# A change to a kernel

A Trainium2 kernel in raw Bass for eight cores. Each change is traced through the code before it is run; then its result is given, and at the end why.

## The inputs

From the reference program:

~~~python
kernel_name = 'mk_cond_resid_d1_seqx_r2_7c2c72'
_drawn_inputs = setup_inputs
def setup_inputs(seed: int=0):
    np.random.seed(seed)
    _w = jnp.asarray
    def _rec_inputs():
        import jax
        import jax.numpy as jnp
        _rk = jax.random.key(seed)
        x = 7.22e-05 + 1 * jax.random.normal(jax.random.fold_in(_rk, 1), (32, 512, 512), jnp.float32)
        _lenS = 512 - jax.random.randint(jax.random.fold_in(_rk, 7), (32,), 0, max(1, 512 // 4) + 1, jnp.int32)
        _lenS2 = 512 - jax.random.randint(jax.random.fold_in(_rk, 8), (32,), 0, max(1, 512 // 4) + 1, jnp.int32)
        cond_512 = 0.0061147 + 1.02565 * jax.random.normal(jax.random.fold_in(_rk, 11), (32, 256), jnp.float32)
        return (x, cond_512)
    x, cond_512 = _rec_inputs()
    def _L0_cond_setup():
        import jax, jax.numpy as jnp
        import numpy as np
        import math
        HEAD_NUM = 16
        EPS = 1e-08
        def modulated_linear(x, s, aff_w, aff_b, w, b):
            style = s @ aff_w.T + aff_b
            w_mod = w[None, :, :] * style[:, None, :]
            demod = jax.lax.rsqrt(jnp.sum(w_mod * w_mod, axis=2) + EPS)
            w_mod = w_mod * demod[:, :, None]
            return jnp.einsum('bni,boi->bno', x, w_mod) + b
        key = jax.random.key(seed)
        ks = jax.random.split(key, 6)
        B, N, F, S = (8, 512, 512, 256)
        return {'x': jax.random.normal(ks[0], (B, N, F), dtype=jnp.float32), 's': jax.random.normal(ks[1], (B, S), dtype=jnp.float32), 'k_aff_w': jax.random.normal(ks[2], (F, S), dtype=jnp.float32) * 0.02, 'k_aff_b': jnp.ones((F,), dtype=jnp.float32), 'k_w': jax.random.normal(ks[3], (F, F), dtype=jnp.float32) * 0.02, 'k_b': jnp.zeros((F,), dtype=jnp.float32), 'o_aff_w': jax.random.normal(ks[4], (F, S), dtype=jnp.float32) * 0.02, 'o_aff_b': jnp.ones((F,), dtype=jnp.float32), 'o_w': jax.random.normal(ks[5], (F, F), dtype=jnp.float32) * 0.02, 'o_b': jnp.zeros((F,), dtype=jnp.float32)}
    _L0_cond_all = _L0_cond_setup()
    _L0_cond_in = {k: v for k, v in _L0_cond_all.items() if k in ('k_aff_w', 'k_aff_b', 'k_w', 'k_b', 'o_aff_w', 'o_aff_b', 'o_w', 'o_b')}
    del _L0_cond_all
    return {'x': x, 'cond_512': cond_512, 'L0_cond_k_aff_w': _L0_cond_in['k_aff_w'], 'L0_cond_k_aff_b': _L0_cond_in['k_aff_b'], 'L0_cond_k_w': _L0_cond_in['k_w'], 'L0_cond_k_b': _L0_cond_in['k_b'], 'L0_cond_o_aff_w': _L0_cond_in['o_aff_w'], 'L0_cond_o_aff_b': _L0_cond_in['o_aff_b'], 'L0_cond_o_w': _L0_cond_in['o_w'], 'L0_cond_o_b': _L0_cond_in['o_b']}
def setup_inputs(seed=0):
    import zlib
    import numpy as np
    out = dict(_drawn_inputs(seed))
    spreads = {'L0_cond_k_aff_b': (1.0, 0.2),
     'L0_cond_k_b': (0.0, 0.1),
     'L0_cond_o_aff_b': (1.0, 0.2),
     'L0_cond_o_b': (0.0, 0.1)}
    factors = {}
    for name, (base, spread) in spreads.items():
        noise = np.random.default_rng([zlib.crc32(name.encode()), seed]).standard_normal(out[name].shape)
        drawn = base * np.exp(spread * noise) if base else spread * noise
        out[name] = jnp.asarray(drawn.astype(out[name].dtype))
    for name, factor in factors.items():
        out[name] = (out[name] * factor).astype(out[name].dtype)
    return out
~~~

## The kernel

This version passes the check below. Parts that the changes do not touch are left out, as marked.

~~~python
from contextlib import ExitStack
import concourse.bass as bass
from concourse import mybir
from concourse.alu_op_type import AluOpType as ALU
F32 = mybir.dt.float32
F32R = mybir.dt.float32r
ACT = mybir.ActivationFunctionType
AX_X = mybir.AxisListType.X
P = 128
CORES = 8
B = 32 // CORES
N, F, S = 512, 512, 256
H, D = 16, 32
C = F // P
SC = S // P
HC = H // C
G = N // P
Q = 4
QT = P // Q
PAIRS = QT // 2
OCT = QT // 8
BLK = 2 * H
NQ = B * Q
SCALE = float(D) ** -0.5
EPS = 1e-8
DMA = 16
AFF_BK, AFF_BO, BIAS_O = (C * n for n in range(3))
BIAS_K = 3 * C
COND = BIAS_K + H
PAIR_MASK = COND + SC * 32
PART = PAIR_MASK + 2
IDENT = PART + B
CONSTS = IDENT + P
HALF = P // 2
ITEMS = [("k", b, c, None) for b in range(B) for c in range(C)]
ITEMS += [("o", b, c, None) for b in range(B - 1) for c in range(C)]
ITEMS += [("o", B - 1, c, half) for half in range(2) for c in range(C)]
FIRST_O = B * C
LAST_O = FIRST_O + (B - 1) * C
ROUNDS = NQ // 2
FILLS = [[5, 6, 7], [8, 9], [10, 11], [12, 13], [14, 15, 16], [17, 18, 19], [20, 21, 22], [23, 24, 25]]
AFTER = FILLS[-1][-1] + 1
SPLITS = {3: 0, 5: 1}
def in_other_bank(p):
    return 2 <= p < C or p >= AFTER and (p - AFTER) % 4 >= 2
def in_front(p):
    return max((o for o in range(p) if (in_other_bank(o), o % 2) == (in_other_bank(p), p % 2)), default=None)
def place_of(c, hh):
    return C * hh + c
def build(nc, x, consts_in, turn_in, k_aff_t, k_w_t, o_aff_t, o_w_t, out):
# ... lines 51 to 53 left out
    with ExitStack() as ctx:
        def sb(name, shape, dtype=F32):
            return ctx.enter_context(nc.sbuf_tensor(name, shape, dtype))
        consts = sb("consts", [P, CONSTS])
# ... lines 58 to 65 left out
        demod_k = sb("demod_k", [P, H, B])
# ... lines 67 to 69 left out
        small = sb("small", [P, 1])
        xs = sb("xs", [P, B, C, N])
        split = sb("split", [P, 2, 2, C, N], F32R)
        kt = sb("kt", [P, 2, P, H])
        kd = sb("kd", [P, G, 2 * PAIRS, BLK])
        vs = sb("vs", [P, Q * OCT, P])
        ex = sb("ex", [P, 2, 512])
# ... lines 77 to 90 left out
        oc_last = oc[:, :, :, :].rearrange("p g c t -> p (g c t)").rearrange("p (s g c t) -> p s g c t", s=2, g=G, c=C)
        ident = consts[:, IDENT:IDENT + P]
        cond = consts[:, COND:COND + SC * 32].rearrange("p (k b) -> p k b", k=SC)
        part = consts[:, PART:PART + B]
        pair_mask = consts[:, PAIR_MASK:PAIR_MASK + 2]
        names = """
            consts_loaded turn_loaded aff_o_loaded wo_loaded zeroed
            style_k_ps style_o_ps var_k_ps turned_k_ps var_o_ps wk_squared wo_squared wo_hi wo_lo
            padded parts_ps parts_out factors_k factors_o root_k root_o split_hi split_lo proj_ps
            wk_act wk_pool half_ps kt_act kt_dve kd_dve kd_act kd_landed s_ps v_ps
            max_ready shifted exp_ready sum_ready inv_ready inv_masked
            prob_ready turned pt_act pt_dve pt_pool vs_ready av_ps ot_ready x_biased o_out stored""".split()
        s = {name: ctx.enter_context(nc.semaphore(name)) for name in names}
        def sems(name, count):
            return [ctx.enter_context(nc.semaphore(f"{name}{n}")) for n in range(count)]
        aff_k_loaded = sems("aff_k_loaded", 2)
        wk_loaded = sems("wk_loaded", C)
        x0_loaded = sems("x0_loaded", C)
        x_loaded = sems("x_loaded", B)
        oc_landed = sems("oc_landed", B + 1)
        oc_pool = sems("oc_pool", B + 1)
        def bank_pair(name):
            return ctx.enter_context(nc.psum_tensor(name, [P, 2, 512], F32))
        ps_p = bank_pair("ps_p")
        ps_s = bank_pair("ps_s")
        ps_v = bank_pair("ps_v")
        ps_a = bank_pair("ps_a")
        REGROUP = [(hh, g) for g in range(G) for hh in range(HC)]
        OF_POOL = [hg for n, hg in enumerate(REGROUP) if n in (3, 6, 9, 11, 13, 15)]
        OF_SP = [hg for hg in REGROUP if hg not in OF_POOL]
        def by_group(tile):
            return tile.rearrange("p (g t) -> p g t", g=G)
        def half_of(tile, half):
            return by_group(tile)[:, :, HALF * half:HALF * half + HALF]
        def kd_dma(eng, r, g):
            rows, slot, k = slice(32 * g, 32 * g + 32), 2 * r // Q % 2, 2 * r % Q
            return eng.dma_start(kd[rows, g, :, :].rearrange("p n f -> p (n f)"),
                                 kt[rows, slot, QT * k:QT * k + 2 * QT, :].rearrange("p t h -> p (t h)"))
        def oc_dma(eng, b, hh, g):
            return eng.dma_start(oc[32 * hh:32 * hh + 32, g, :, :], ot[32 * g:32 * g + 32, b % 2, HC * hh:HC * hh + HC, :])
        def oc_last_dma(eng, half, hh, g):
            return eng.dma_start(oc_last[32 * hh:32 * hh + 32, half, g, :, :],
                                 ot_last[32 * g:32 * g + 32, half, HC * hh:HC * hh + HC, :])
        def operand(b, i, half):
            return oc[:, :, i, :] if half is None else oc_last[:, half, :, i, :]
        def bank_of(p):
            return (ps_a if in_other_bank(p) else ps_p)[:, p % 2, :]
        def late_bank(p):
            return (ps_v if p < 2 else ps_s)[:, p % 2, :]
        block = ctx.enter_context(nc.Block())
        @block.sync
        def _(sp):
            def load():
                affine = k_aff_t.rearrange("(k p) i -> p k i", p=P)
                sp.dma_start(aff_k[:, :, 0:F // 2], affine[:, :, 0:F // 2]).then_inc(aff_k_loaded[0], DMA)
                sp.dma_start(consts[:, :], consts_in).then_inc(s["consts_loaded"], DMA)
                for c in range(2):
                    sp.dma_start(wk[:, c, :], wk_v[c]).then_inc(wk_loaded[c], DMA)
                    sp.dma_start(xs[:, 0, c, :], x_v[0, c]).then_inc(x0_loaded[c], DMA)
                sp.dma_start(aff_k[:, :, F // 2:F], affine[:, :, F // 2:F]).then_inc(aff_k_loaded[1], DMA)
                for c in range(2, C):
                    sp.dma_start(wk[:, c, :], wk_v[c]).then_inc(wk_loaded[c], DMA)
                for c in range(2, C):
                    sp.dma_start(xs[:, 0, c, :], x_v[0, c]).then_inc(x0_loaded[c], DMA)
                sp.dma_start(to_group[:, :, :], turn_in).then_inc(s["turn_loaded"], DMA)
                sp.wait_ge(s["half_ps"], 2)
                sp.dma_start(xs[:, 1, :, :], x_v[1].rearrange("c p n -> p c n")).then_inc(x_loaded[1], DMA)
                sp.wait_ge(s["proj_ps"], 1)
                sp.dma_start(wo_t[:, :, :], o_w_t.rearrange("(c p) o -> p c o", p=P)).then_inc(s["wo_loaded"], DMA)
                sp.dma_start(aff_o[:, :, :], o_aff_t.rearrange("(k p) i -> p k i", p=P)).then_inc(s["aff_o_loaded"], DMA)
            def load_x(b):
                sp.dma_start(xs[:, b, :, :], x_v[b].rearrange("c p n -> p c n")).then_inc(x_loaded[b], DMA)
            def diagonal(r):
                sp.wait_ge(s["kt_act"], C * (2 * r // Q) + C)
                if r == 1:
                    sp.wait_ge(s["kt_dve"], C)
                sp.wait_ge(s["s_ps"], 2 * r)
                for g in range(G):
                    kd_dma(sp, r, g).then_inc(s["kd_landed"], DMA)
            def regroup_out(b):
                sp.wait_ge(s["ot_ready"], Q * b + Q)
                if b == 0:
                    sp.wait_ge(s["wo_lo"], C)
                    sp.wait_ge(s["wo_squared"], C)
                else:
                    sp.wait_ge(s["split_lo"], C * b)
                for hh, g in OF_SP:
                    oc_dma(sp, b, hh, g).then_inc(oc_landed[b], DMA)
            def regroup_last(half):
                sp.wait_ge(s["ot_ready"], NQ - 2 + 2 * half)
                if half == 0:
                    sp.wait_ge(s["split_lo"], C * (B - 1))
                for hh, g in OF_SP:
                    oc_last_dma(sp, half, hh, g).then_inc(oc_landed[B - 1 + half], DMA)
            def store(b, c):
                done = C * b + c + 1 if b < B - 1 else C * B + c + 1
                sp.wait_ge(s["o_out"], done)
                sp.dma_start(out_v[b, c], xs[:, b, c, :]).then_inc(s["stored"], DMA)
            load()
            sp.wait_ge(s["s_ps"], 1)
            load_x(2)
            diagonal(1)
# ... lines 193 to 208 left out
            store(1, C - 1)
            regroup_last(1)
            for b in range(2, B):
                for c in range(C):
                    store(b, c)
            sp.wait_ge(s["stored"], B * C * DMA)
        @block.tensor
        def _(pe):
            def warm_up(bank, count):
                pe.wait_ge(s["padded"], 1)
                zeros = ex[:, 0, 0:2 * P]
                for _ in range(count):
                    nc.tensor.matmul(bank[:, 0:2 * P], zeros[:, 0:P], zeros, start=True, stop=True)
            def style_k(bank, half):
                if half == 0:
                    pe.wait_ge(s["consts_loaded"], DMA)
                pe.wait_ge(aff_k_loaded[half], DMA)
                for c in range(2 * half, 2 * half + 2):
                    for k in range(SC):
                        last = nc.tensor.matmul(bank[:, B * c:B * c + B], aff_k[:, k, P * c:P * c + P],
                                                cond[:, k, 0:B], start=(k == 0), stop=(k == SC - 1))
                last.then_inc(s["style_k_ps"], 1)
            def style_o(bank):
                pe.wait_ge(s["aff_o_loaded"], DMA)
                for c in range(C):
                    for k in range(SC):
                        last = nc.tensor.matmul(bank[:, B * c:B * c + B], aff_o[:, k, P * c:P * c + P],
                                                cond[:, k, 0:B], start=(k == 0), stop=(k == SC - 1))
                last.then_inc(s["style_o_ps"], 1)
            def partial_rows(bank, chunks, columns, rows):
                for k in range(chunks):
                    last = nc.tensor.matmul(bank[32 * k:32 * k + 32, :], columns[:, k, :], rows[:, k, :],
                                            start=True, stop=True)
                last.then_inc(s["parts_ps"], 1)
            def sum_parts(n, chunks, rows, bank, done):
                pe.wait_ge(s["parts_out"], n)
                used = slice(0, 32 * chunks)
                for c in range(C):
                    last = nc.tensor.matmul(bank[:, B * c:B * c + B], rows[used, P * c:P * c + P], part[used, :],
                                            start=True, stop=True)
                last.then_inc(s[done], 1)
            def turn_variance(bank):
                pe.wait_ge(s["turn_loaded"], DMA)
                pe.wait_ge(s["factors_k"], 5)
                for hh in range(HC):
                    last = nc.tensor.matmul(bank[:, C * B * hh:C * B * hh + C * B], to_group[:, hh, :],
                                            var_k[:, :, :].rearrange("p c b -> p (c b)"), start=True, stop=True)
                last.then_inc(s["turned_k_ps"], 1)
            def bank_free(p):
                o = in_front(p)
                if p in (AFTER + 2, AFTER + 3):
                    pe.wait_ge(s["ot_ready"], NQ - 2 + p % 2 + 1)
                elif o < FIRST_O:
                    pe.wait_ge(s["kt_act"], o + 1)
                else:
                    pe.wait_ge(s["o_out"], o - FIRST_O + 1)
            def keys(p):
                _, b, c, _ = ITEMS[p]
                bank = bank_of(p)
                bank_free(p)
                if c == 0:
                    pe.wait_ge(s["wk_pool"], C * b)
                    pe.wait_ge(x_loaded[b], DMA)
                for hh in range(HC):
                    for i in range(C):
                        for g in range(G):
                            last = nc.tensor.matmul(bank[32 * g:32 * g + 32, P * hh:P * hh + P],
                                                    wk_of[:, b % 2, i, P * c + D * hh:P * c + D * hh + D],
                                                    xs[:, b, i, P * g:P * g + P], start=(i == 0), stop=(i == C - 1))
                last.then_inc(s["proj_ps"], 1)
            def first_keys(p, half):
                bank = bank_of(p) if half == 0 else late_bank(p)
                for hh in range(HC):
                    for i in range(2 * half, 2 * half + 2):
                        if p == 0 and hh == 0:
                            pe.wait_ge(s["wk_act"], i + 1)
                            pe.wait_ge(x0_loaded[i], DMA)
                        for g in range(G):
                            last = nc.tensor.matmul(bank[32 * g:32 * g + 32, P * hh:P * hh + P],
                                                    wk_of[:, 0, i, P * p + D * hh:P * p + D * hh + D],
                                                    xs[:, 0, i, P * g:P * g + P], start=(i % 2 == 0), stop=(i % 2 == 1))
                last.then_inc(s["half_ps" if half == 0 else "proj_ps"], 1)
            def outputs(p):
                _, b, c, half = ITEMS[p]
                bank = bank_of(p)
                if half is not None:
                    bank = bank[:, 0:G * HALF]
                operands = C * b + (C if half else 0)
                bank_free(p)
                for i in range(C):
                    if c == 0:
                        pe.wait_ge(s["split_lo"], operands + i + 1)
                        if b == 0:
                            pe.wait_ge(s["wo_lo"], i + 1)
                    for a, d in ((0, 0), (0, 1), (1, 0)):
                        moving = split[:, b % 2, d, i, :]
                        if half is not None:
                            moving = half_of(moving, half)
                        last = nc.tensor.matmul(bank, wo[:, a, i, P * c:P * c + P], moving,
                                                start=(i == 0 and a == d), stop=(i == C - 1 and a == 1))
                last.then_inc(s["proj_ps"], 1)
            def projection(p):
                if p < FIRST_O:
                    keys(p)
                else:
                    outputs(p)
            def scores(q):
                b, k = divmod(q, Q)
                if q < 2:
                    pe.wait_ge(s[("kd_dve", "kd_act")[q]], 1)
                else:
                    pe.wait_ge(s["kd_landed"], q // 2 * G * DMA)
                if q >= 2:
                    pe.wait_ge(s["shifted"], q - 1)
                for u in range(OCT):
                    for pair in range(4):
                        tok = QT * k + 8 * u + 2 * pair
                        last = nc.tensor.matmul(
                            ps_s[32 * pair:32 * pair + 32, q % 2, P * u:P * u + P],
                            kt[:, b % 2, tok:tok + 2, :].rearrange("p t h -> p (t h)"),
                            kd[:, :, PAIRS * (q % 2) + 4 * u + pair, :], start=True, stop=True)
                last.then_inc(s["s_ps"], 1)
            def values(q):
                b, k = divmod(q, Q)
                if q >= 2:
                    pe.wait_ge(s["vs_ready"], q - 1)
                for u in range(OCT):
                    tok = QT * k + 8 * u
                    last = nc.tensor.transpose(ps_v[:, q % 2, P * u:P * u + P],
                                               kt[:, b % 2, tok:tok + 8, :].rearrange("p t h -> p (t h)"), ident)
                last.then_inc(s["v_ps"], 1)
            def attention(q):
                k = q % Q
# ... lines 342 to 348 left out
                    pe.wait_ge(s["factors_o"], 3)
                for u in range(OCT):
                    for g in range(G):
                        last = nc.tensor.matmul(ps_a[32 * g:32 * g + 32, q % 2, P * u:P * u + P],
                                                vs[:, OCT * k + u, 32 * g:32 * g + 32], pt[:, q % 2, g, u, :],
                                                start=True, stop=True)
                last.then_inc(s["av_ps"], 1)
            warm_up(ps_s[:, 1, :], 7)
            style_k(ps_v[:, 0, :], 0)
            warm_up(ps_s[:, 1, :], 16)
            first_keys(0, 0)
            style_k(ps_v[:, 0, :], 1)
            first_keys(1, 0)
            pe.wait_ge(s["factors_k"], 4)
            pe.wait_ge(s["wk_squared"], C)
            partial_rows(ps_v[:, 1, :], C, style_sq[:, 0, :, :], wk_sq)
            first_keys(2, 0)
            sum_parts(1, C, ex[:, 0, :], ps_s[:, 0, :], "var_k_ps")
            first_keys(3, 0)
            turn_variance(ps_s[:, 1, :])
            first_keys(0, 1)
            first_keys(1, 1)
            first_keys(2, 1)
            pe.wait_ge(s["factors_k"], 9)
            first_keys(3, 1)
            keys(C)
            for r in range(ROUNDS):
                scores(2 * r)
                scores(2 * r + 1)
                values(2 * r)
                values(2 * r + 1)
                if r == 0:
                    style_o(ps_a[:, 0, :])
                    projection(FILLS[0][0])
# ... lines 383 to 399 left out
        def _(act):
            def wo_high(i):
                nc.scalar.activation(wo[:, 0, i, :], wo_t[:, i, :], ACT.Copy).then_inc(s["wo_hi"], 1)
            def scale_wk(i):
                act.wait_ge(wk_loaded[i], DMA)
                act.wait_ge(s["factors_k"], 1 + i // 2 * 2)
                nc.scalar.activation(wk_of[:, 0, i, :], wk[:, i, :], ACT.Copy,
                                     scale=style[:, 0, i, 0:1]).then_inc(s["wk_act"], 1)
            def split_high(b, i, half=None):
                dst = split[:, b % 2, 0, i, :]
                dst = by_group(dst) if half is None else half_of(dst, half)
                nc.scalar.activation(dst, operand(b, i, half), ACT.Copy,
                                     scale=style[:, 1, i, b:b + 1]).then_inc(s["split_hi"], 1)
            def slot_free(b):
                if b >= 2:
                    act.wait_ge(s["proj_ps"], FIRST_O + C * (b - 1))
            def split_out(b, i):
                if i == 0:
                    slot_free(b)
                    act.wait_ge(oc_landed[b], len(OF_SP) * DMA)
                    act.wait_ge(oc_pool[b], len(OF_POOL) * DMA)
                split_high(b, i)
            def split_last_out(half):
                b = B - 1
                if half == 0:
                    slot_free(b)
                act.wait_ge(oc_landed[b + half], len(OF_SP) * DMA)
                act.wait_ge(oc_pool[b + half], len(OF_POOL) * DMA)
                for i in range(C):
                    split_high(b, i, half)
            def keys_out(p):
                _, b, c, _ = ITEMS[p]
                if b == 0:
                    act.wait_ge(s["half_ps"], p + 1)
                else:
                    act.wait_ge(s["proj_ps"], p + 1)
                if b >= 2:
                    act.wait_ge(s["v_ps"], Q * (b - 1))
                for hh in range(HC):
                    n = place_of(c, hh)
                    last = nc.scalar.activation(kt[:, b % 2, :, n], bank_of(p)[:, P * hh:P * hh + P], ACT.Identity,
                                                bias=consts[:, BIAS_K + n:BIAS_K + n + 1],
                                                scale=demod_k[:, n, b:b + 1])
                last.then_inc(s["kt_act"], 1)
            def first_diagonal(q):
                act.wait_ge(s["zeroed"], 1)
                act.wait_ge(s["kt_dve"], C)
                for g in range(G):
                    rows = slice(32 * g, 32 * g + 32)
                    last = nc.scalar.activation(
                        kd[rows, g, PAIRS * q:PAIRS * q + PAIRS, :],
                        kt[rows, 0, QT * q:QT * q + QT, :].rearrange("p t h -> p (t h)").rearrange(
                            "p (n f) -> p n f", n=PAIRS), ACT.Copy)
                last.then_inc(s["kd_act"], 1)
            def load_sqrt():
                act.wait_ge(s["padded"], 1)
                nc.scalar.activation(small[:, :], ex[:, 0, 0:1], ACT.Sqrt)
            def load_exp():
                nc.scalar.activation(small[:, :], consts[:, BIAS_O:BIAS_O + 1], ACT.Exp)
            def parts_out(n, bank, rows):
                act.wait_ge(s["parts_ps"], n)
                nc.scalar.activation(rows, bank, ACT.Copy).then_inc(s["parts_out"], 1)
            def exps(q):
                act.wait_ge(s["shifted"], q + 1)
                nc.scalar.activation(ex[:, q % 2, :], ex[:, q % 2, :], ACT.Exp, scale=SCALE).then_inc(s["exp_ready"], 1)
            def spread(q):
                act.wait_ge(s["turned"], q + 1)
                if q == 0:
                    act.wait_ge(s["zeroed"], 2)
                if q >= 2:
                    act.wait_ge(s["av_ps"], q - 1)
                for pair in range(2):
                    rows = slice(32 * pair, 32 * pair + 32)
                    last = nc.scalar.activation(
                        pt[rows, q % 2, :, :, 32 * pair:32 * pair + 32].rearrange("p g u f -> p u g f"),
                        turned[rows, q % 2, :].rearrange("p (u g f) -> p u g f", u=OCT, g=G), ACT.Copy)
                last.then_inc(s["pt_act"], 1)
            def values_out(q):
                k = q % Q
                act.wait_ge(s["v_ps"], q + 1)
                if q >= Q:
                    act.wait_ge(s["av_ps"], q - Q + 1)
                nc.scalar.activation(vs[:, OCT * k:OCT * k + OCT, :],
                                     ps_v[:, q % 2, :].rearrange("p (u f) -> p u f", u=OCT),
                                     ACT.Copy).then_inc(s["vs_ready"], 1)
            def attention_out(q):
                b, k = divmod(q, Q)
                act.wait_ge(s["av_ps"], q + 1)
                if k == 0 and b >= 2:
                    act.wait_ge(oc_landed[b - 2], len(OF_SP) * DMA)
                    act.wait_ge(oc_pool[b - 2], len(OF_POOL) * DMA)
                if b < B - 1:
                    dst = ot[:, b % 2, :, QT * k:QT * k + QT]
# ... lines 493 to 497 left out
            load_sqrt()
            act.wait_ge(s["consts_loaded"], DMA)
            for i in range(C):
                scale_wk(i)
            parts_out(1, ps_v[:, 1, :], ex[:, 0, :])
            act.wait_ge(s["turned_k_ps"], 1)
            nc.scalar.activation(root_of_k[:, :, :].rearrange("p h b -> p (h b)"), ps_s[:, 1, 0:H * B],
                                 ACT.Sqrt).then_inc(s["root_k"], 1)
            load_exp()
            act.wait_ge(s["factors_k"], 9)
            for p in range(C):
                keys_out(p)
            first_diagonal(1)
            keys_out(C)
            for r in range(ROUNDS):
                q0, q1 = 2 * r, 2 * r + 1
                exps(q0)
                exps(q1)
                values_out(q0)
                values_out(q1)
# ... lines 518 to 529 left out
                if r == 1:
                    act.wait_ge(s["factors_o"], 3)
                    nc.scalar.activation(root_of_o[:, :, :], var_o[:, :, :], ACT.Sqrt).then_inc(s["root_o"], 1)
                    load_exp()
                if r in SPLITS:
# ... lines 535 to 539 left out
                if r == 0:
                    act.wait_ge(s["wo_loaded"], DMA)
                    for i in range(C):
                        wo_high(i)
# ... lines 544 to 548 left out
        def _(dve):
            def wo_low(i):
                dve.wait_ge(s["wo_hi"], i + 1)
                nc.vector.tensor_tensor(wo[:, 1, i, :], wo_t[:, i, :], wo[:, 0, i, :].bitcast(F32),
                                        ALU.subtract).then_inc(s["wo_lo"], 1)
            def split_low(b, i, half=None):
                high, low = split[:, b % 2, 0, i, :], split[:, b % 2, 1, i, :]
                high, low = (by_group(t) if half is None else half_of(t, half) for t in (high, low))
                dve.wait_ge(s["split_hi"], C * b + (C if half else 0) + i + 1)
                nc.vector.scalar_tensor_tensor(out=low, in0=operand(b, i, half), scalar=style[:, 1, i, b:b + 1],
                                               in1=high.bitcast(F32),
                                               op0=ALU.mult, op1=ALU.subtract).then_inc(s["split_lo"], 1)
            def styles(m, bank, chunks, done, n):
                bias = consts[:, (AFF_BK, AFF_BO)[m]:(AFF_BK, AFF_BO)[m] + C]
                cols = slice(B * chunks.start, B * chunks.stop)
                nc.vector.tensor_tensor(style[:, m, chunks, :], bank[:, cols].rearrange("p (c b) -> p c b", b=B),
                                        bias[:, chunks].unsqueeze(2).to_broadcast([P, chunks.stop - chunks.start, B]),
                                        ALU.add).then_inc(s[done], 1)
                dve.wait_ge(s[done], n)
                nc.vector.tensor_tensor(style_sq[:, m, chunks, 0:B], style[:, m, chunks, :], style[:, m, chunks, :],
                                        ALU.mult).then_inc(s[done], 1)
            def add_eps(var, bank, ready, done):
                dve.wait_ge(s[ready], 1)
                nc.vector.tensor_scalar(var, bank[:, 0:C * B].rearrange("p (c b) -> p c b", c=C),
                                        EPS, None, ALU.add).then_inc(s[done], 1)
            def inverse_root(var, tmp, res, root, done, n):
                dve.wait_ge(s[root], 1)
                nc.vector.reciprocal(res, tmp).then_inc(s[done], 1)
                dve.wait_ge(s[done], n + 1)
                nc.vector.tensor_tensor(tmp, res, res, ALU.mult).then_inc(s[done], 1)
                dve.wait_ge(s[done], n + 2)
                nc.vector.scalar_tensor_tensor(out=tmp, in0=tmp, scalar=-0.5, in1=var,
                                               op0=ALU.mult, op1=ALU.mult).then_inc(s[done], 1)
                dve.wait_ge(s[done], n + 3)
                nc.vector.scalar_tensor_tensor(out=res, in0=tmp, scalar=1.5, in1=res,
                                               op0=ALU.add, op1=ALU.mult).then_inc(s[done], 1)
            def first_keys_out(p):
                _, b, c, _ = ITEMS[p]
                dve.wait_ge(s["proj_ps"], p + 1)
                dve.wait_ge(s["kt_act"], p + 1)
                for hh in range(HC):
                    n = place_of(c, hh)
                    last = nc.vector.scalar_tensor_tensor(out=kt[:, 0, :, n], in0=late_bank(p)[:, P * hh:P * hh + P],
                                                          scalar=demod_k[:, n, b:b + 1], in1=kt[:, 0, :, n],
                                                          op0=ALU.mult, op1=ALU.add)
                last.then_inc(s["kt_dve"], 1)
            def first_diagonal(q):
                dve.wait_ge(s["zeroed"], 1)
                dve.wait_ge(s["kt_dve"], C)
                for g in range(G):
                    rows = slice(32 * g, 32 * g + 32)
                    last = nc.vector.tensor_copy(
                        kd[rows, g, PAIRS * q:PAIRS * q + PAIRS, :],
                        kt[rows, 0, QT * q:QT * q + QT, :].rearrange("p t h -> p (t h)").rearrange(
                            "p (n f) -> p n f", n=PAIRS))
                last.then_inc(s["kd_dve"], 1)
            def by_token(tile):
                return tile.rearrange("p (n j) -> p n j", j=H)
            def across(columns):
                return columns.unsqueeze(2).to_broadcast([P, 32, H])
            def maxima(q):
                r = q % 2
                dve.wait_ge(s["s_ps"], q + 1)
                nc.vector.tensor_reduce(mx[:, r, :], by_token(ps_s[:, r, :]), AX_X, ALU.max).then_inc(s["max_ready"], 1)
            def shift(q):
                r = q % 2
                if q >= 2:
                    dve.wait_ge(s["prob_ready"], q - 1)
                dve.wait_ge(s["max_ready"], q + 1)
                nc.vector.tensor_tensor(by_token(ex[:, r, :]), by_token(ps_s[:, r, :]), across(mx[:, r, :]),
                                        ALU.subtract).then_inc(s["shifted"], 1)
            def sums(q):
                r = q % 2
                dve.wait_ge(s["exp_ready"], q + 1)
                nc.vector.tensor_reduce(mx[:, r, :], by_token(ex[:, r, :]), AX_X, ALU.add).then_inc(s["sum_ready"], 1)
            def inverses(q):
                r = q % 2
                dve.wait_ge(s["sum_ready"], q + 1)
                nc.vector.reciprocal(inv[:, r, :], mx[:, r, :]).then_inc(s["inv_ready"], 1)
            def mask_inverses(q):
                pairs = inv[:, q % 2, :].rearrange("p (n t) -> p n t", t=2)
                dve.wait_ge(s["inv_ready"], q + 1)
                nc.vector.tensor_tensor(pairs, pairs, pair_mask.unsqueeze(1).to_broadcast([P, 16, 2]),
                                        ALU.mult).then_inc(s["inv_masked"], 1)
            def turn(q):
                r = q % 2
                dve.wait_ge(s["prob_ready"], q + 1)
                if q >= 2:
                    dve.wait_ge(s["pt_act"], q - 1)
                    dve.wait_ge(s["pt_pool"], q - 1)
                nc.vector.transpose(turned[:, r, :], prob[:, r, :]).then_inc(s["turned"], 1)
            def spread(q):
                dve.wait_ge(s["turned"], q + 1)
                if q == 0:
                    dve.wait_ge(s["zeroed"], 2)
                if q >= 2:
                    dve.wait_ge(s["av_ps"], q - 1)
                rows = slice(32 * 2, 32 * 2 + 32)
                nc.vector.tensor_copy(
                    pt[rows, q % 2, :, :, 32 * 2:32 * 2 + 32].rearrange("p g u f -> p u g f"),
                    turned[rows, q % 2, :].rearrange("p (u g f) -> p u g f", u=OCT, g=G)).then_inc(s["pt_dve"], 1)
            def finish(p):
                _, b, c, half = ITEMS[p]
                rows = xs[:, b, c, :]
                bank = bank_of(p)
                if half is not None:
                    rows, bank = half_of(rows, half), by_group(bank[:, 0:G * HALF])
                dve.wait_ge(s["proj_ps"], p + 1)
                dve.wait_ge(s["x_biased"], C * b + c + 1)
                nc.vector.scalar_tensor_tensor(out=rows, in0=bank, scalar=demod_o[:, c, b:b + 1], in1=rows,
                                               op0=ALU.mult, op1=ALU.add).then_inc(s["o_out"], 1)
            nc.vector.memset(ex[:, 0, 0:2 * P], 0.0).then_inc(s["padded"], 1)
            nc.vector.memset(style_sq[:, :, :, :], 0.0).then_inc(s["padded"], 1)
            dve.wait_ge(s["padded"], 2)
            dve.wait_ge(s["consts_loaded"], DMA)
            for half in range(2):
                dve.wait_ge(s["style_k_ps"], half + 1)
                styles(0, ps_v[:, 0, :], slice(2 * half, 2 * half + 2), "factors_k", 2 * half + 1)
            add_eps(var_k[:, :, :], ps_s[:, 0, :], "var_k_ps", "factors_k")
            inverse_root(ps_s[:, 1, 0:H * B].rearrange("p (h b) -> p h b", h=H), root_of_k[:, :, :], demod_k[:, :, :],
                         "root_k", "factors_k", 5)
            dve.wait_ge(s["factors_k"], 9)
            for p in range(C):
                first_keys_out(p)
            first_diagonal(0)
            for r in range(ROUNDS):
                q0, q1 = 2 * r, 2 * r + 1
                maxima(q0)
                shift(q0)
                maxima(q1)
                shift(q1)
                if r == 0:
# ... lines 681 to 722 left out
        def _(pool):
            def scale_wk(b, i):
                rows = style[:, 0, i, b:b + 1].to_broadcast([P, F])
                nc.gpsimd.tensor_tensor(wk_of[:, b % 2, i, :], wk[:, i, :], rows, ALU.mult).then_inc(s["wk_pool"], 1)
            def square(w_t, w_sq, i, done):
                nc.gpsimd.tensor_tensor(w_sq[:, i, :], w_t[:, i, :], w_t[:, i, :], ALU.mult).then_inc(s[done], 1)
            def normalize(q):
                r = q % 2
                pool.wait_ge(s["inv_masked"], q + 1)
                if q >= 2:
                    pool.wait_ge(s["turned"], q - 1)
                nc.gpsimd.tensor_tensor(prob[:, r, :].rearrange("p (n j) -> p n j", j=H),
                                        ex[:, r, :].rearrange("p (n j) -> p n j", j=H),
                                        inv[:, r, :].unsqueeze(2).to_broadcast([P, 32, H]),
                                        ALU.mult).then_inc(s["prob_ready"], 1)
            def spread(q):
                pool.wait_ge(s["prob_ready"], q // 2 * 2 + 2)
                pool.wait_ge(s["turned"], q + 1)
                if q >= 2:
                    pool.wait_ge(s["av_ps"], q - 1)
                rows = slice(32 * 3, 32 * 3 + 32)
                nc.gpsimd.tensor_copy(
                    pt[rows, q % 2, :, :, 32 * 3:32 * 3 + 32].rearrange("p g u f -> p u g f"),
                    turned[rows, q % 2, :].rearrange("p (u g f) -> p u g f", u=OCT, g=G)).then_inc(s["pt_pool"], 1)
            def regroup_out(b):
                pool.wait_ge(s["ot_ready"], Q * b + Q)
                if b == 0:
                    pool.wait_ge(s["wo_lo"], C)
                else:
                    pool.wait_ge(s["split_lo"], C * b)
                for hh, g in OF_POOL:
                    oc_dma(pool, b, hh, g).then_inc(oc_pool[b], DMA)
            def regroup_last(half):
                pool.wait_ge(s["ot_ready"], NQ - 2 + 2 * half)
                if half == 0:
                    pool.wait_ge(s["split_lo"], C * (B - 1))
                for hh, g in OF_POOL:
                    oc_last_dma(pool, half, hh, g).then_inc(oc_pool[B - 1 + half], DMA)
            def add_bias(b, c):
                rows = xs[:, b, c, :]
                pool.wait_ge(s["pt_pool"], 2 * (C * b + c) // 4 * 2 + 2)
                pool.wait_ge(s["proj_ps"], C * b + C)
                nc.gpsimd.tensor_tensor(rows, rows, consts[:, BIAS_O + c:BIAS_O + c + 1].to_broadcast([P, N]),
                                        ALU.add).then_inc(s["x_biased"], 1)
            nc.gpsimd.memset(kd[:, :, :, :], 0.0).then_inc(s["zeroed"], 1)
            for i in range(C):
                pool.wait_ge(wk_loaded[i], DMA)
                square(wk, wk_sq, i, "wk_squared")
            pool.wait_ge(s["factors_k"], 3)
            for i in range(C):
                scale_wk(1, i)
# ... lines 774 to 777 left out
            for r in range(ROUNDS):
# ... lines 779 to 786 left out
                if r < 2:
                    pool.wait_ge(s["pt_pool"], 2 * r + 2)
                    pool.wait_ge(s["proj_ps"], C * r + C)
                    for i in range(C):
                        scale_wk(r + 2, i)
# ... lines 792 to 796 left out
def kernel(x, cond_512, L0_cond_k_aff_w, L0_cond_k_aff_b, L0_cond_k_w, L0_cond_k_b,
# ... lines 798 to 801 left out
    def columns(v):
        return np.asarray(v).reshape(-1, P).T
# ... lines 804 to 808 left out
    bias_k = np.tile(np.asarray(L0_cond_k_b).reshape(C, HC, D).transpose(2, 1, 0).reshape(D, H), (G, 1))
# ... lines 810 to 818 left out
    for core in range(CORES):
# ... lines 820 to 822 left out
        consts = np.concatenate([columns(L0_cond_k_aff_b), columns(L0_cond_o_aff_b), columns(L0_cond_o_b),
                                 bias_k, cond_t.reshape(P, -1), pair_mask, part, np.eye(P, dtype=np.float32)], axis=1)
# ... lines 825 to 827 left out
    args = [nc.dram_tensor(f"in_{name}", a.shape, F32, kind="ExternalInput").ap() for name, a in per_core[0].items()]
    out = nc.dram_tensor("out", (B, F, N), F32, kind="ExternalOutput").ap()
# ... lines 830 to 834 left out
~~~

## The check

Each version is built for the chip and then run in the instruction-level simulator with its race detector on. The run must end, and the outputs must be finite and agree with the reference within bounds. A version can fail by a data race, a semaphore race, a deadlock, NaN or inf, wrong values, a read of memory that it has not written, or a refusal by the build. The simulator fills memory that was never written with NaN and refuses most reads of bytes that still belong to an earlier tile. The race detector takes semaphore waits and drains, with what follows from them, as order. Queue order serves between TensorE's matmuls and transposes, except in the row-tile case below; on another engine it does not order a compute instruction's write after an earlier compute instruction's read, whatever the distance. It also counts as data races, when nothing orders them, two engines on one PSUM bank and 32-partition quadrant, reads included; two matmuls from different row tiles of one tiling mode into one bank and quadrant; and two Pool instructions in which different Q7 cores both read or both write the same 16 partitions, the cores being counted from each operand's start partition. A wait on an engine's compute instruction covers its earlier compute instructions. Most reads of SBUF or PSUM bytes last written under another tensor's name are refused, padding included.

## Change 1, to the kernel above

~~~diff
--- before.py
+++ after.py
@@ -97,7 +97,7 @@
             consts_loaded turn_loaded aff_o_loaded wo_loaded zeroed
             style_k_ps style_o_ps var_k_ps turned_k_ps var_o_ps wk_squared wo_squared wo_hi wo_lo
             padded parts_ps parts_out factors_k factors_o root_k root_o split_hi split_lo proj_ps
-            wk_act wk_pool half_ps kt_act kt_dve kd_dve kd_act kd_landed s_ps v_ps
+            wk_act wk_pool kt_act kt_dve kd_dve kd_act kd_landed s_ps v_ps
             max_ready shifted exp_ready sum_ready inv_ready inv_masked
             prob_ready turned pt_act pt_dve pt_pool vs_ready av_ps ot_ready x_biased o_out stored""".split()
         s = {name: ctx.enter_context(nc.semaphore(name)) for name in names}
@@ -135,8 +135,6 @@
             return oc[:, :, i, :] if half is None else oc_last[:, half, :, i, :]
         def bank_of(p):
             return (ps_a if in_other_bank(p) else ps_p)[:, p % 2, :]
-        def late_bank(p):
-            return (ps_v if p < 2 else ps_s)[:, p % 2, :]
         block = ctx.enter_context(nc.Block())
         @block.sync
         def _(sp):
@@ -153,17 +151,17 @@
                 for c in range(2, C):
                     sp.dma_start(xs[:, 0, c, :], x_v[0, c]).then_inc(x0_loaded[c], DMA)
                 sp.dma_start(to_group[:, :, :], turn_in).then_inc(s["turn_loaded"], DMA)
-                sp.wait_ge(s["half_ps"], 2)
+                sp.wait_ge(s["proj_ps"], 1)
                 sp.dma_start(xs[:, 1, :, :], x_v[1].rearrange("c p n -> p c n")).then_inc(x_loaded[1], DMA)
-                sp.wait_ge(s["proj_ps"], 1)
+                sp.wait_ge(s["proj_ps"], 2)
                 sp.dma_start(wo_t[:, :, :], o_w_t.rearrange("(c p) o -> p c o", p=P)).then_inc(s["wo_loaded"], DMA)
                 sp.dma_start(aff_o[:, :, :], o_aff_t.rearrange("(k p) i -> p k i", p=P)).then_inc(s["aff_o_loaded"], DMA)
             def load_x(b):
                 sp.dma_start(xs[:, b, :, :], x_v[b].rearrange("c p n -> p c n")).then_inc(x_loaded[b], DMA)
             def diagonal(r):
-                sp.wait_ge(s["kt_act"], C * (2 * r // Q) + C)
+                sp.wait_ge(s["kt_act"], C * (2 * r // Q) + C // 2)
                 if r == 1:
-                    sp.wait_ge(s["kt_dve"], C)
+                    sp.wait_ge(s["kt_dve"], C // 2)
                 sp.wait_ge(s["s_ps"], 2 * r)
                 for g in range(G):
                     kd_dma(sp, r, g).then_inc(s["kd_landed"], DMA)
@@ -215,7 +213,7 @@
         @block.tensor
         def _(pe):
             def warm_up(bank, count):
-                pe.wait_ge(s["padded"], 1)
+                pe.wait_ge(s["padded"], 2)
                 zeros = ex[:, 0, 0:2 * P]
                 for _ in range(count):
                     nc.tensor.matmul(bank[:, 0:2 * P], zeros[:, 0:P], zeros, start=True, stop=True)
@@ -259,7 +257,10 @@
                 if p in (AFTER + 2, AFTER + 3):
                     pe.wait_ge(s["ot_ready"], NQ - 2 + p % 2 + 1)
                 elif o < FIRST_O:
-                    pe.wait_ge(s["kt_act"], o + 1)
+                    if o < C and o % 2:
+                        pe.wait_ge(s["kt_dve"], o // 2 + 1)
+                    else:
+                        pe.wait_ge(s["kt_act"], o // 2 + 1 if o < C else o + 1 - C // 2)
                 else:
                     pe.wait_ge(s["o_out"], o - FIRST_O + 1)
             def keys(p):
@@ -276,18 +277,18 @@
                                                     wk_of[:, b % 2, i, P * c + D * hh:P * c + D * hh + D],
                                                     xs[:, b, i, P * g:P * g + P], start=(i == 0), stop=(i == C - 1))
                 last.then_inc(s["proj_ps"], 1)
-            def first_keys(p, half):
-                bank = bank_of(p) if half == 0 else late_bank(p)
+            def first_keys(p):
+                bank = bank_of(p)
                 for hh in range(HC):
-                    for i in range(2 * half, 2 * half + 2):
+                    for i in range(C):
                         if p == 0 and hh == 0:
                             pe.wait_ge(s["wk_act"], i + 1)
                             pe.wait_ge(x0_loaded[i], DMA)
                         for g in range(G):
                             last = nc.tensor.matmul(bank[32 * g:32 * g + 32, P * hh:P * hh + P],
                                                     wk_of[:, 0, i, P * p + D * hh:P * p + D * hh + D],
-                                                    xs[:, 0, i, P * g:P * g + P], start=(i % 2 == 0), stop=(i % 2 == 1))
-                last.then_inc(s["half_ps" if half == 0 else "proj_ps"], 1)
+                                                    xs[:, 0, i, P * g:P * g + P], start=(i == 0), stop=(i == C - 1))
+                last.then_inc(s["proj_ps"], 1)
             def outputs(p):
                 _, b, c, half = ITEMS[p]
                 bank = bank_of(p)
@@ -355,22 +356,18 @@
                 last.then_inc(s["av_ps"], 1)
             warm_up(ps_s[:, 1, :], 7)
             style_k(ps_v[:, 0, :], 0)
-            warm_up(ps_s[:, 1, :], 16)
-            first_keys(0, 0)
+            warm_up(ps_s[:, 1, :], 20)
+            pe.wait_ge(s["factors_k"], 1)
             style_k(ps_v[:, 0, :], 1)
-            first_keys(1, 0)
             pe.wait_ge(s["factors_k"], 4)
             pe.wait_ge(s["wk_squared"], C)
             partial_rows(ps_v[:, 1, :], C, style_sq[:, 0, :, :], wk_sq)
-            first_keys(2, 0)
+            first_keys(0)
             sum_parts(1, C, ex[:, 0, :], ps_s[:, 0, :], "var_k_ps")
-            first_keys(3, 0)
+            first_keys(1)
             turn_variance(ps_s[:, 1, :])
-            first_keys(0, 1)
-            first_keys(1, 1)
-            first_keys(2, 1)
-            pe.wait_ge(s["factors_k"], 9)
-            first_keys(3, 1)
+            first_keys(2)
+            first_keys(3)
             keys(C)
             for r in range(ROUNDS):
                 scores(2 * r)
@@ -429,10 +426,7 @@
                     split_high(b, i, half)
             def keys_out(p):
                 _, b, c, _ = ITEMS[p]
-                if b == 0:
-                    act.wait_ge(s["half_ps"], p + 1)
-                else:
-                    act.wait_ge(s["proj_ps"], p + 1)
+                act.wait_ge(s["proj_ps"], p + 1)
                 if b >= 2:
                     act.wait_ge(s["v_ps"], Q * (b - 1))
                 for hh in range(HC):
@@ -443,7 +437,8 @@
                 last.then_inc(s["kt_act"], 1)
             def first_diagonal(q):
                 act.wait_ge(s["zeroed"], 1)
-                act.wait_ge(s["kt_dve"], C)
+                act.wait_ge(s["kt_act"], C // 2)
+                act.wait_ge(s["kt_dve"], C // 2)
                 for g in range(G):
                     rows = slice(32 * g, 32 * g + 32)
                     last = nc.scalar.activation(
@@ -453,7 +448,7 @@
                 last.then_inc(s["kd_act"], 1)
             def load_sqrt():
                 act.wait_ge(s["padded"], 1)
-                nc.scalar.activation(small[:, :], ex[:, 0, 0:1], ACT.Sqrt)
+                nc.scalar.activation(small[:, :], small[:, :], ACT.Sqrt)
             def load_exp():
                 nc.scalar.activation(small[:, :], consts[:, BIAS_O:BIAS_O + 1], ACT.Exp)
             def parts_out(n, bank, rows):
@@ -505,7 +500,7 @@
                                  ACT.Sqrt).then_inc(s["root_k"], 1)
             load_exp()
             act.wait_ge(s["factors_k"], 9)
-            for p in range(C):
+            for p in range(0, C, 2):
                 keys_out(p)
             first_diagonal(1)
             keys_out(C)
@@ -585,16 +580,16 @@
             def first_keys_out(p):
                 _, b, c, _ = ITEMS[p]
                 dve.wait_ge(s["proj_ps"], p + 1)
-                dve.wait_ge(s["kt_act"], p + 1)
                 for hh in range(HC):
                     n = place_of(c, hh)
-                    last = nc.vector.scalar_tensor_tensor(out=kt[:, 0, :, n], in0=late_bank(p)[:, P * hh:P * hh + P],
-                                                          scalar=demod_k[:, n, b:b + 1], in1=kt[:, 0, :, n],
-                                                          op0=ALU.mult, op1=ALU.add)
+                    last = nc.vector.tensor_scalar(kt[:, 0, :, n], bank_of(p)[:, P * hh:P * hh + P],
+                                                   demod_k[:, n, b:b + 1], consts[:, BIAS_K + n:BIAS_K + n + 1],
+                                                   ALU.mult, ALU.add)
                 last.then_inc(s["kt_dve"], 1)
             def first_diagonal(q):
                 dve.wait_ge(s["zeroed"], 1)
-                dve.wait_ge(s["kt_dve"], C)
+                dve.wait_ge(s["kt_act"], C // 2)
+                dve.wait_ge(s["kt_dve"], C // 2)
                 for g in range(G):
                     rows = slice(32 * g, 32 * g + 32)
                     last = nc.vector.tensor_copy(
@@ -657,9 +652,10 @@
                 dve.wait_ge(s["x_biased"], C * b + c + 1)
                 nc.vector.scalar_tensor_tensor(out=rows, in0=bank, scalar=demod_o[:, c, b:b + 1], in1=rows,
                                                op0=ALU.mult, op1=ALU.add).then_inc(s["o_out"], 1)
+            nc.vector.memset(small[:, :], 0.0).then_inc(s["padded"], 1)
             nc.vector.memset(ex[:, 0, 0:2 * P], 0.0).then_inc(s["padded"], 1)
             nc.vector.memset(style_sq[:, :, :, :], 0.0).then_inc(s["padded"], 1)
-            dve.wait_ge(s["padded"], 2)
+            dve.wait_ge(s["padded"], 3)
             dve.wait_ge(s["consts_loaded"], DMA)
             for half in range(2):
                 dve.wait_ge(s["style_k_ps"], half + 1)
@@ -668,7 +664,7 @@
             inverse_root(ps_s[:, 1, 0:H * B].rearrange("p (h b) -> p h b", h=H), root_of_k[:, :, :], demod_k[:, :, :],
                          "root_k", "factors_k", 5)
             dve.wait_ge(s["factors_k"], 9)
-            for p in range(C):
+            for p in range(1, C, 2):
                 first_keys_out(p)
             first_diagonal(0)
             for r in range(ROUNDS):
~~~

### Trace

1. The hunks in order.
 - Names: `half_ps` and `late_bank` go.
 - SP load: `xs[:, 1]` waits `proj_ps` 1 and `wo_t` waits `proj_ps` 2.
 - `diagonal`: `kt_act` needs `C * (2 * r // Q) + C // 2`, and `kt_dve` needs C//2.
 - `warm_up`: `padded` 2.
 - `bank_free`: items below C are split between `kt_act` and `kt_dve`.
 - `first_keys`: one accumulation of four chunks into `bank_of(p)`, incrementing `proj_ps`.
 - PE prologue: reordered, 20 warm-ups, a new `factors_k` 1 wait, the `factors_k` 9 wait removed.
 - ACT: `keys_out` for items 0 and 2, `first_diagonal` waits, `load_sqrt` on `small`.
 - DVE: `first_keys_out` by `tensor_scalar` for items 1 and 3, `first_diagonal` waits, a new memset of `small`, own `padded` wait 3.

2. `padded`. DVE now increments it three times: `small` (1), `ex` (2), `style_sq` (3). `load_sqrt` waits 1, which covers the bytes it reads. `warm_up` waits 2, which covers `ex[:, 0, 0:256]`. DVE waits 3 before it writes `style_sq`. One engine makes all increments, so each threshold has one meaning.

3. `load_sqrt` now reads `small`, and `load_exp` later writes it on the same engine with no wait naming the first. Is the write after the read unordered? `scale_wk` comes after `load_sqrt` on ACT and increments `wk_act`. PE waits `wk_act` 4 in `first_keys(0)`, then issues `turn_variance`, whose increment ACT awaits by `act.wait_ge(s["turned_k_ps"], 1)` before `load_exp`. A wait on an engine's compute instruction covers its earlier compute instructions, so the chain orders the pair.

4. Bank `ps_v[:, 0]`. `style_k` half 1 writes the bank that DVE reads for half 0. `pe.wait_ge(s["factors_k"], 1)` follows the add that reads it; the square that makes count 2 reads only SBUF. Half 1 is read by the add that makes count 3, and PE waits 4. The later `values(0)` write is therefore behind both reads. The Trainium skill's PSUM page calls same-bank, same-quadrant accesses by two engines collisions even at different columns; here these are separated.

5. `ps_v[:, 1]` takes `partial_rows`, then ACT `parts_out` reads it. PE waits `parts_out` 1 in `sum_parts`, well before `values(1)`. `ex[:, 0]` is rewritten by `parts_out` only after `parts_ps`, behind the warm-up reads on PE.

6. `ps_s`. `sum_parts` writes bank 0, DVE `add_eps` reads it and makes `factors_k` 5, which `turn_variance` awaits. `turn_variance` writes bank 1; ACT takes the root from it and DVE reads it up to `factors_k` 8. With the PE wait for 9 gone, can PE hit bank 1 early? Its next write there is `scores(1)`, which waits `kd_act` 1. ACT reaches `first_diagonal(1)` only past `act.wait_ge(s["factors_k"], 9)`. No PE write to bank 1 remains between.

7. `first_keys` accumulation. Items 0..3 go to `ps_p[0]`, `ps_p[1]`, `ps_a[0]`, `ps_a[1]`. For each `hh`, chunks i=0..3 run with `start=(i == 0)`, `stop=(i == C - 1)`; the four `g` values use separate quadrants. A start clears the bits of a whole bank and quadrant, per the Trainium skill's PSUM page, but the former `hh` group there is already finished, so its data survives. At p=0, hh=0 the inner waits are `wk_act` 1..4 and `x0_loaded[0..3]`; later items follow on the same queue. All values get four chunks.

8. `proj_ps` counts. Items 0..3 make 1..4, `keys(4)` makes 5, so `p + 1` still holds. `keys_out(0)` waits 1, `keys_out(2)` waits 3, DVE waits 2 and 4. Pool's wait `C * r + C` is 4 at r=0, by which time all reads of `wk_of[:, 0]` are finished.

9. `kt_act` counts. Items 0, 2 make 1, 2; items 4, 5, 6, 7 make 3..6; item 15 makes 14. `bank_free(4)`: o=0, waits `kt_act` 1. `bank_free(5)`: o=1, waits `kt_dve` 1 (item 1). `bank_free(6)`: o=4, waits 4+1-2=3, item 4. `bank_free(7)`: o=5, waits 4. For p=28 and 29, o is 2 and 3, but the `ot_ready` branch is taken. `diagonal(1)` waits 2 and `kt_dve` 2; `diagonal(2)` waits 6; `diagonal(7)` waits 14. Each equals the last item of its batch.

10. `ps_a` after the first keys. `style_o` and `attention(0)` write bank 0, whose reader is ACT item 2; `attention(1)` writes bank 1, whose reader is DVE item 3. PE passes `scores(0)`, which waits `kd_dve`; DVE had waited `kt_act` 2 and `kt_dve` 2. Both reads are over.

11. `kt` completeness. `place_of` gives 4·hh+c, so ACT writes even columns and DVE odd ones, with no shared bytes. Both `first_diagonal`s wait for both counters, including their own engine's, which matters because the VectorE page says its drain does not make a read after a write safe. `scores(0)` inherits both from `kd_dve`, `scores(1)` from `kd_act`.

12. The new `tensor_scalar`: PSUM fp32 in, SBUF fp32 out, both [128, 128]. Its two pointer scalars, `demod_k` and the bias column of `consts`, are both F32 and so share a dtype, as the VectorE page requires. Argument order matches `add_eps`. It computes psum·demod + bias, what ACT computes for its items. `factors_k` 9 and `consts_loaded` are already awaited on DVE.

13. Does a cycle arise? SP issues all of `wk`, x of batch 0 and `to_group` before the `proj_ps` 1 wait. PE reaches `first_keys(0)` after `wk_squared` 4 and `factors_k` 4, neither of which needs `proj_ps`. ACT finishes `scale_wk` before `parts_out`; DVE gets `var_k_ps`, then `root_k`. `keys(4)` needs `x_loaded[1]`, issued after `proj_ps` 1, and `kt_act` 1. Every wait has a producer ahead of it.

14. Timing of loads: `wo_t` now starts after item 1, possibly before `turn_variance`. Most tile declarations are left out, so sharing with `to_group` cannot be judged. Attention lines, remaining loop lines and `kernel` are partly left out; nothing is guessed there.

15. Weighing: no fault was found. The riskiest new access is `scores(1)` on `ps_s[:, 1]` after the dropped wait, closed by `act.wait_ge(s["factors_k"], 9)` before `kd_act`; next is `small`, closed by `turned_k_ps`. The forecast is that the check passes.

Verdict before the run: it passes the check (chance of passing: 88 in 100).

### Result

The version passed the check. It also gave the right result on a Trainium2 chip.

## Why change 1 passed

A near version failed with a data race:

~~~text
PsumBankConflict: PSUM bank conflict (core 0): PE WRITE(ps_v) and the earlier DVE READ(ps_v) both use PSUM bank 4, partitions 0-31, and nothing orders them: the earlier instruction is DVE instruction #3 and engine PE is only synchronized with DVE instructions through #1.
Prior Instruction I-2656 : DVE TensorTensor wait:S[style_k_ps]>=1 out=[dt.float32@style_set:[[32, 128], [1, 8]]] in=[dt.float32@ps_v_set:[[1024, 128], [1, 8]], dt.float32@consts_set:[[226, 128], [1, 2], [0, 4]]] op=AluOpType.add  update:S[factors_k]++1
[cut]
~~~

From that version to this one (the hunks that bear on the fault; 11 others are left out):

~~~diff
--- before.py
+++ after.py
@@ -357,4 +358,5 @@
             style_k(ps_v[:, 0, :], 0)
             warm_up(ps_s[:, 1, :], 20)
+            pe.wait_ge(s["factors_k"], 1)
             style_k(ps_v[:, 0, :], 1)
             pe.wait_ge(s["factors_k"], 4)
~~~

The place most easily broken is bank `ps_v[:, 0, :]`. `style_k` half 0 fills columns 0 to 7, DVE reads them to add the bias, and `style_k` half 1 then writes columns 8 to 15 of the same bank. In the original kernel `first_keys(0, 0)` stood between. It waits `wk_act` 1, and ACT increments that only after `factors_k` 1, which is the DVE add. The change puts all first keys after `style_k` half 1, so that chain disappears. `pe.wait_ge(s["factors_k"], 1)` replaces it, and `factors_k` 1 is incremented by the add itself.

The near version lacks this line. Its message names I-2656, the DVE TensorTensor that waits `style_k_ps` 1, reads eight columns of `ps_v` and updates `factors_k`. The message counts it as DVE instruction #3 and has PE synchronized with DVE only through #1, so no PE wait had reached the add; the memsets and `padded` waits of the near version are not printed. The PE write is cut from the message, but the printed lines leave only `style_k(ps_v[:, 0, :], 1)`: half 0 comes before the add, which waits for its `style_k_ps` 1, the warm-ups write `ps_s`, and what follows half 1 is behind `factors_k` 4. The twenty warm-up matmuls take time but give no order.

The deciding rule is in the message and on the Trainium skill's PSUM page: two engines on one bank and quadrant need an order, even at different columns.

The trace in hindsight. The forecast was right. Step 4 decided it: it names the bank, quotes `factors_k` 1, and notes that the square behind count 2 reads only SBUF. Recounted: `factors_k` runs 1 to 4 over two halves, 5 in `add_eps`, 6 to 9 in `inverse_root`, with the last read of `ps_s[:, 1]` at 8. `kt_act` is 2 after batch 0 and 14 after item 15.

Step 15 ranks `scores(1)` above the bank of step 4, where the near version broke. Step 14 left open whether `wo_t` shares bytes with `to_group`; that and step 10's `attention` rest on lines left out. The passing run, and the chip's right result, settle that neither fails.

To carry over. When work is moved off a queue between two writes of one PSUM bank, check whether its waits were what ordered the second write after another engine's read of the first, even at other columns, and find the line that now does so.
